# Decoder layer: fixed-point self-attention, cross-attention, gated expert mixture

A Trainium2 kernel in raw Bass, and a series of changes to it. Each change is traced through the code, then its result is given.

Each engine runs its own instruction stream, and semaphores alone order them. Self-attention loops over eight head pairs and four batches. Its outputs are projected on PE for two token ranges, and `attention_out` on DVE turns each projection into `x1` and normalised `xn`, and for the first range also writes query rows. In cross-attention PE fills numbered slots in `pair[n % 2]` and raises `slot_full`, while DVE reads each slot and raises `slot_done`. Pool splits each group's row maxima into three bf16 parts, PE transposes them, and sync loads them into `qstack` as shift rows. After `LEAD` pairs of chunks, score tiles, ACT exponentials and value products are interleaved with the remaining chunks, and eight experts are then summed into `acc`.

## The inputs

The reference program's inputs, by name, type and shape:

~~~text
x: float32 [4, 256, 128]
ctx_1024: float32 [4, 1601, 128]
mask_Bx1xSxS2_ff0: float32 [4, 1, 256, 1601]
L0_attn_w_qkv: float32 [3072, 128]
L0_attn_w_proj: float32 [128, 1024]
L0_attn_b_proj: float32 [128]
L0_xattn_wo_w: float32 [128, 128]
L0_xattn_wo_b: float32 [128]
L0_ffn_Wgate: float32 [128, 8]
L0_ffn_bgate: float32 [8]
L0_ffn_W1: float32 [8, 128, 256]
L0_ffn_b1: float32 [8, 256]
L0_ffn_W2: float32 [8, 128, 256]
L0_ffn_b2: float32 [8, 256]
L0_ffn_Wg: float32 [8, 256, 256]
L0_ffn_bg: float32 [8, 256]
L0_ffn_Wl: float32 [8, 256, 256]
L0_ffn_bl: float32 [8, 256]
L0_ffn_W3: float32 [8, 256, 128]
L0_ffn_b3: float32 [8, 128]
~~~

## The kernel

This version passes the check below. Parts that the changes do not touch are left out, as marked.

~~~python
import concourse.bass as bass
from concourse import mybir
from contextlib import ExitStack
F32 = mybir.dt.float32
BF16 = mybir.dt.bfloat16
I16 = mybir.dt.int16
U32 = mybir.dt.uint32
ALU = mybir.AluOpType
ACT = mybir.ActivationFunctionType
AX = mybir.AxisListType
RMAX = bass.bass_isa.ReduceOp.max
B, S, D = 4, 256, 128
T = B * S
NT = T // 128
S2 = 1601
KT = (S2 + 127) // 128
KFULL = S2 // 128
KTAIL = S2 - KFULL * 128
H, DH = 16, 64
HP = H // 2
XD = D // H
HG = H // 4
NE, FF = 8, 256
NG = 2 * HG
FXP = 4096.0
NUDGE = 1.0 + 2.0 ** -22
LN_EPS = 1e-5
LOWEST = -3.0e38
MAGIC = 1.5 * 2.0 ** 23
OUT_TILES = ((0, S // 128), (S // 128, NT))
FFN_TILES = ((0, NT - S // 128), (NT - S // 128, NT))
PRODUCTS = ((0, 0), (1, 0), (2, 0), (0, 1), (1, 1), (0, 2), (1, 2))
KROWS = 8 * 7
SHIFT = KROWS
SROWS = KROWS + 3
BURST = 12
GROUPS = B * HG
STEPS = KT * GROUPS
PAIRS = STEPS
CHUNK = 512
REST = S2 - 3 * CHUNK
LEAD = 22
SETTLED = 4
FINISH = (4, 7, 9)
def event_of(n):
    return 2 * (n // 3) + (n % 3 == 2)
EVENTS = event_of(2 * STEPS - 1) + 1
def halves(e):
    return (3 * (e // 2) + 2,) if e % 2 else (3 * (e // 2), 3 * (e // 2) + 1)
def pairs_at(e):
    return range(LEAD + 3 * e // 4, LEAD + 3 * (e + 1) // 4)
def maxima_after(p):
    s, late = divmod(p - (KT - 1) - SETTLED, KT)
    return s if late == 0 and 0 <= s < GROUPS else None
def finish_at(e):
    for b in range(B - 1):
        late = e - event_of(2 * KT * HG * (b + 1) - 1)
        if late in FINISH:
            return b, FINISH.index(late)
    return None
def slot_table():
    order = []
    def pair_of_chunks(p):
        if p < PAIRS:
            order.append(("chunks", p))
        if maxima_after(p) is not None:
            order.append(("maxima", maxima_after(p)))
    for p in range(LEAD):
        pair_of_chunks(p)
    for e in range(EVENTS):
        for p in pairs_at(e):
            pair_of_chunks(p)
        if finish_at(e):
            order.append(("finish",) + finish_at(e))
    order += [("finish", B - 1, piece) for piece in range(3)]
    return {key: n for n, key in enumerate(order)}
SLOT = slot_table()
QUERIES_AT = KT + SETTLED - 1
X2_AT = event_of(2 * (KT * (GROUPS - 2) + KT - 2))
class Chain:
    def __init__(self, eng, sem):
        self.eng, self.sem, self.base, self.n = eng, sem, 0, 0
    def step(self, ins):
        self.n += 1
        ins.then_inc(self.sem, 1)
        self.eng.wait_ge(self.sem, self.base + self.n)
    def later(self, ins):
        self.n += 1
        ins.then_inc(self.sem, 1)
    def join(self):
        self.eng.wait_ge(self.sem, self.base + self.n)
    def repetition(self, start, i, steps):
        self.base, self.n = start + i * steps, 0
    def after(self, start, repetitions, steps):
        assert self.n == steps, (self.n, steps)
        self.base, self.n = start + repetitions * steps, 0
def wait(eng, semaphore, value):
    if not isinstance(value, int) or value > 0:
        eng.wait_ge(semaphore, value)
def settle(eng, tally, i):
    if not isinstance(i, int):
        eng.sem_inc(tally, 1)
def batch_of(hp, b, steps):
    n = b + steps
    return (hp, n) if 0 <= n < B else (hp + 1, n - B) if n >= B else (hp - 1, n + B)
def repeat(eng, count, body):
    body(0)
    with eng.Fori(1, count - 1) as i:
        body(i)
    body(count - 1)
def decoder_layer(nc, x, ctx_in, mask, w_qkv, w_proj, b_proj, wo_w, wo_b, Wgate, bgate,
                  W1, b1, W2, b2, Wg, bg, Wl, bl, W3, b3, out):
    stack = ExitStack()
    with stack:
        def sb(name, shape, dt=F32):
            return stack.enter_context(nc.sbuf_tensor(name, shape, dt))
        def sem(name):
            return stack.enter_context(nc.semaphore(name))
# ... lines 119 to 166 left out
        mask_sb = sb("mask_sb", [128, 2, S2])
        v_nat = mask_sb[:, :, :].rearrange("p t k -> p (t k)")[:, 0:KT * D].rearrange("p (t d) -> p t d", t=KT)
        v_next = sb("v_next", [128, KT, D])
        VW = XD + 1
        v_aug = sb("v_aug", [128, KT, H * VW + 32 - VW])
        wpT = sb("wpT", [128, HP, D])
        region_k = sb("region_k", [128, 8 * S2])
# ... lines 174 to 177 left out
        at = 0
        def cut(region, size):
            nonlocal at
            at += size
            return region[:, at - size:at]
        qf = cut(region_p, T)
        kf = cut(region_p, T)
# ... lines 185 to 195 left out
        pT = cut(region_p, 2 * 3 * CHUNK).rearrange("p (u c) -> p u c", u=2)
        v_odd = cut(region_p, KT * (H * VW + 32 - VW)).rearrange("p (t c) -> p t c", t=KT)
        xoT = cut(region_p, HG * S).rearrange("p (g q) -> p g q", g=HG)
        cnat = cut(region_p, 2 * D).rearrange("p (t d) -> p t d", t=2)
# ... lines 200 to 213 left out
        region_g = sb("region_g", [128, HP * T])
        oT = region_g[:, :].rearrange("p (h t) -> p h t", h=HP)
        at = 0
        w1_sb = cut(region_g, 2 * FF).rearrange("p (u f) -> p u f", u=2)
# ... lines 218 to 224 left out
        pair = [stack.enter_context(nc.psum_tensor(f"pair{i}", [128, 1024], F32)) for i in range(4)]
        st_bank = (pair[2][:, 0:512], pair[2][:, 512:1024], pair[3][:, 0:512])
        def qkv_home(hp, c):
            return pair[(2, 0, 1)[c]] if isinstance(hp, int) and hp == 0 else pair[2]
        kimg = nc.dram_tensor("kimg", (B, 128, HP, S2), BF16, kind="Internal").ap()
# ... lines 230 to 277 left out
        proj_mm = sem("proj_mm")
        x1_made = sem("x1_made")
        qpads_made = sem("qpads_made")
        qhigh_made = sem("qhigh_made")
# ... lines 282 to 322 left out
        CTX_ORDER = (2, 3, 0, 1)
        ctx_home = (v_nat, v_next, v_nat, v_next)
        def ctx_load(eng, b, home, signal):
            eng.dma_start(home[:, 0:KFULL, :],
                          ctx_in[b, 0:KFULL * 128, :].rearrange("(t p) d -> p t d", p=128)).then_inc(signal, 16)
            eng.dma_start(home[0:KTAIL, KFULL, :], ctx_in[b, KFULL * 128:S2, :]).then_inc(signal, 16)
        def expert_load(sp, e, u):
            sp.dma_start(w1_sb[:, u, :], W1[e]).then_inc(wexp_loaded[u], 16)
            sp.dma_start(w2_sb[:, u, :], W2[e]).then_inc(wexp_loaded[u], 16)
            sp.dma_start(wg_sb[:, u, :, :], Wg[e].rearrange("(k p) f -> p k f", p=128)).then_inc(wexp_loaded[u], 16)
            sp.dma_start(wl_sb[:, u, :, :], Wl[e].rearrange("(k p) f -> p k f", p=128)).then_inc(wexp_loaded[u], 16)
            sp.dma_start(w3_sb[:, u, :, :], W3[e].rearrange("(k p) f -> p k f", p=128)).then_inc(wexp_loaded[u], 16)
        @block.sync
        def _(sp):
# ... lines 337 to 341 left out
            for a in range(2):
                sp.dma_start(xo[:, :].rearrange("o (g a e) -> o a g e", g=HG, a=2)[:, a, :, :],
                             wo_w.rearrange("o (a g e) -> o a g e", a=2, g=HG)[:, a, :, :]).then_inc(small_loaded, 16)
            for n, v in enumerate((b1, b2, bg, bl)):
                sp.dma_start(bias_nat[16 * n:16 * n + 16, :], v.rearrange("e (h f) -> (e h) f", h=2)).then_inc(small_loaded, 16)
            sp.dma_start(bproj_bc[:, :], b_proj.partition_broadcast(128)).then_inc(small_loaded, 16)
            sp.dma_start(wob_bc[:, :], wo_b.partition_broadcast(128)).then_inc(small_loaded, 16)
            sp.dma_start(bgate_bc[:, :], bgate.partition_broadcast(128)).then_inc(small_loaded, 16)
            sp.dma_start(wgate[:, :], Wgate).then_inc(small_loaded, 16)
            sp.dma_start(b3_sb[:, :], b3).then_inc(small_loaded, 16)
            def weights_load(hp):
                sp.wait_ge(w_T, hp)
                sp.dma_start(wnat[:, :, :], w_rows[bass.ds(hp * 128, 128), :, :]).then_inc(wnat_loaded, 16)
            def image_store(k):
                sp.wait_ge(kparts_made, k + 1)
                for p, (i, j) in enumerate(PRODUCTS):
                    for a in range(2):
                        sp.dma_start(kimg[CTX_ORDER[k], 64 * a + 8 * p:64 * a + 8 * p + 8, :, :].rearrange("d h k -> h d k"),
                                     kparts[64 * a:64 * a + 64, k % 2, j, :]).then_inc(kimg_written[k % 2], 16)
            for k in range(2, 4):
                sp.wait_ge(ctx_T, 2 * (k - 1))
                ctx_load(sp, CTX_ORDER[k], ctx_home[k], ctx_loaded[k % 2])
                if k == 2:
                    weights_load(1)
                    image_store(0)
            weights_load(2)
            image_store(1)
            weights_load(3)
            image_store(2)
            image_store(3)
            for hp in range(4, HP):
                weights_load(hp)
            def ones_load(u):
                for a in range(2):
                    sp.dma_start(kstack[64 * a + SHIFT:64 * a + SROWS, u, :, :],
                                 ones.unsqueeze(1).broadcast_to([SROWS - SHIFT, HP, S2])).then_inc(ones_loaded, 16)
            for k in range(2):
                sp.wait_ge(kimg_written[k], 448)
            sp.wait_ge(ones_made, 1)
            ones_load(0)
            ones_load(1)
            def shift_load(s):
                b, g = divmod(s, HG)
                sp.wait_ge(slot_done, SLOT["maxima", s] + 1)
                for a in range(2):
                    sp.dma_start(qstack[b][64 * a + SHIFT:64 * a + SROWS, 2 * g:2 * g + 2, :].rearrange("i j q -> i (j q)"),
                                 nmT[12 * a:12 * a + 12, s % 2, :]).then_inc(shift_loaded, 16)
            for s in range(GROUPS):
                shift_load(s)
                b, g = divmod(s, HG)
                if s >= GROUPS - 2:
                    expert_load(sp, s - (GROUPS - 2), s - (GROUPS - 2))
            with sp.Fori(1, NE // 2) as r:
                for u in range(2):
                    sp.wait_ge(y_mm, 4 * r - 2 + 2 * u)
                    expert_load(sp, 2 * r + u, u)
            sp.wait_ge(y_added, 2 * NE)
            sp.dma_start(out_tiles, acc[:, :, :]).then_inc(out_written, 16)
            sp.wait_ge(out_written, 16)
        @block.gpsimd
        def _(pool):
            chain = Chain(pool, pool_step)
# ... lines 404 to 421 left out
            def move_values(nat, home, signal):
                for rows, tiles in ((128, slice(0, KFULL)), (KTAIL, slice(KFULL, KT))):
                    dst = home[0:rows, tiles, 0:H * VW].rearrange("p t (h c) -> p t h c", h=H)
                    src = nat[0:rows, tiles, :].rearrange("p t (h c) -> p t h c", h=H)
                    pool.tensor_copy(dst[:, :, :, 0:XD], src).then_inc(signal, 1)
# ... lines 427 to 433 left out
            def keys_load(b):
                for a in range(2):
                    pool.dma_start(kstack[64 * a:64 * a + KROWS, b % 2, :, :],
                                   kimg[b, 64 * a:64 * a + KROWS, :, :]).then_inc(keys_loaded[b % 2], 16)
            def probe_load(u, slot):
                pool.dma_start(mask_sb[:, slot, :], mask_tiles[u // 2, u % 2]).then_inc(probe_loaded[slot], 16)
# ... lines 440 to 448 left out
            def mask_load(b):
                for t in range(2):
                    pool.dma_start(masks[b % 2][:, t, :], mask_tiles[b, t]).then_inc(mask_loaded[t], 16)
            pool.wait_ge(probe_made, NT)
            mask_load(0)
            pool.wait_ge(o_made, B * HP)
            pool.memset(qnat_0.rearrange("p t h (a r) -> p (t h) a r", a=2)[:, :, :, KROWS:64], 0.0).then_inc(qpads_made, 1)
            pool.wait_ge(proj_mm, 2)
            pool.memset(qnat_123.rearrange("p t h (a r) -> p (t h) a r", a=2)[:, :, :, KROWS:64], 0.0).then_inc(qpads_made, 1)
            pool.wait_ge(any_made, 1)
            pool.partition_all_reduce(mask_flag[:, :], mask_any[:, :], 128, RMAX).then_inc(flag_made, 1)
            def mask_clamp(b, t):
                pool.wait_ge(mask_loaded[t], 16 * (b + 1))
                tile = masks[b % 2][:, t, :]
                pool.tensor_scalar(tile, tile, LOWEST, None, ALU.max).then_inc(mclamp_made, 1)
            def split_maxima(s):
                pool.wait_ge(nmax_made, s + 1)
                if s >= 2:
                    pool.wait_ge(slot_done, SLOT["maxima", s - 2] + 1)
                part = nparts[:, s % 2, :].rearrange("p (a i r) -> p a i r", a=2, i=3)
                src, rest = (home[:, s % 2, :].rearrange("p (a r) -> p a r", a=2) for home in (nmax, nrest))
                chain.step(pool.tensor_copy(part[:, :, 0, :], src))
                chain.step(pool.tensor_tensor(rest, src, part[:, :, 0, :], ALU.subtract))
                chain.step(pool.tensor_copy(part[:, :, 1, :], rest))
                chain.step(pool.tensor_tensor(rest, rest, part[:, :, 1, :], ALU.subtract))
                pool.tensor_copy(part[:, :, 2, :], rest).then_inc(nparts_made, 1)
            for t in range(2):
                mask_clamp(0, t)
            pool.wait_ge(xn_made, 3)
            xn_later = xn[:, 2:NT, :].rearrange("p t (h a d) -> p (t h) a d", a=2, d=XD)
            qn_later = qnat_123.rearrange("p t h (a r) -> p (t h) a r", a=2)
            def rows_of(p):
                return qn_later[:, :, :, 8 * p:8 * p + 8]
            chain.step(pool.tensor_copy(rows_of(0), xn_later))
            chain.step(pool.tensor_tensor(xn_later, xn_later, rows_of(0), ALU.subtract))
            pool.tensor_copy(rows_of(3), rows_of(0)).then_inc(qnat_made[1], 1)
            pool.tensor_copy(rows_of(5), rows_of(0)).then_inc(qnat_made[1], 1)
            chain.step(pool.tensor_copy(rows_of(1), xn_later))
            chain.step(pool.tensor_tensor(xn_later, xn_later, rows_of(1), ALU.subtract))
            pool.tensor_copy(rows_of(4), rows_of(1)).then_inc(qnat_made[1], 1)
            pool.tensor_copy(rows_of(6), rows_of(1)).then_inc(qnat_made[1], 1)
            pool.tensor_copy(rows_of(2), xn_later).then_inc(qnat_made[1], 1)
            split_maxima(0)
            pool.wait_ge(x1_made, 2)
            mask_load(1)
            pool.memset(v_odd, 1.0).then_inc(v_odd_set, 1)
            pool.wait_ge(v_odd_set, 1)
            pool.wait_ge(ctx_loaded[1], 64)
            for s in range(1, GROUPS):
                split_maxima(s)
                b, g = divmod(s, HG)
                if 1 <= b < B - 1 and g == 0:
                    pool.wait_ge(st_mm, event_of(2 * KT * HG * b - 1) + 1)
                    keys_load(b + 1)
                    mask_load(b + 1)
                if b + 1 < B and g in (1, 2):
                    mask_clamp(b + 1, g - 1)
                if b + 1 < B and g == 2:
                    if b:
                        pool.wait_ge(v_loaded, 32 * b)
                        pool.wait_ge(xpv_mm, KT * HG * b)
                    move_values(v_next, v_heads[(b + 1) % 2], v_moved)
                    if b + 2 < B:
                        pool.wait_ge(v_moved, 2 * (b + 2))
                        ctx_load(pool, b + 2, v_next, v_loaded)
        @block.tensor
        def _(pe):
            pe.wait_ge(ident_made, 1)
# ... lines 517 to 521 left out
            def ctx_transposes(k, pairs):
                pe.wait_ge(ctx_loaded[k % 2], 32 * (k // 2 + 1))
                for half, tiles in enumerate((range(0, 8), range(8, KT))):
                    if k:
                        pe.wait_ge(ctxT_made, 2 * k + half)
# ... lines 527 to 532 left out
            def xn_transposes(n, home, tiles):
                pe.wait_ge(xn_made, n)
                for i, t in enumerate(range(*tiles)):
                    last = pe.transpose(home[:, i * 128:(i + 1) * 128], xn[:, t, :], ident[:, :])
                last.then_inc(xn_T, 1)
# ... lines 538 to 543 left out
            def weights_T(hp):
                pe.wait_ge(wnat_loaded, 16 * (hp + 1))
                if isinstance(hp, int) and hp == 0:
                    pe.wait_ge(smallT_made, 2)
                for c in range(3):
                    last = pe.transpose(pair[3][:, c * 128:(c + 1) * 128], wnat[:, c, :], ident[:, :])
                last.then_inc(w_T, 1)
# ... lines 551 to 628 left out
                    attn_transposes(hp, b)
                    if first and b:
                        ctx_transposes(b, (2, 2))
            repeat(pe, HP, head_pair)
            attn_values(HP - 1, B - 1)
            def queries_T(b, home):
                if b == 0:
                    pe.wait_ge(qnat_made[0], 5)
                    pe.wait_ge(qpads_made, 1)
                else:
                    pe.wait_ge(qnat_made[1], 5)
                    pe.wait_ge(qpads_made, 2)
                wait(pe, qstack_made, b - 1)
                for t in range(2):
                    for h in range(HP):
                        c = h * S + t * 128
                        last = pe.transpose(home[:, :].bitcast(BF16)[:, c:c + 128],
                                            qnat_0[:, t, h, :] if b == 0 else qnat_123[:, 2 * (b - 1) + t, h, :], identb[:, :])
                last.then_inc(q_T, 1)
            pe.wait_ge(o_made, B * HP)
            for c, tiles in enumerate(OUT_TILES):
                for i, t in enumerate(range(*tiles)):
                    if c and t == NT - 1:
                        queries_T(0, pair[2])
                    for n in range(HP):
                        last = pe.matmul(pair[1 - c][:, i * 128:(i + 1) * 128], oT[:, n, t * 128:(t + 1) * 128],
                                         wpT[:, n, :], start=(n == 0), stop=(n == HP - 1))
                last.then_inc(proj_mm, 1)
            def burst(bank):
                for _ in range(BURST):
                    pe.matmul(bank.rearrange("k (j q) -> k j q", j=4), identb[:, :],
                              identb[:, :].unsqueeze(1).broadcast_to([128, 4, 128]), start=True, stop=True)
            def chunks(p, masked):
                n, (s, c), home = SLOT["chunks", p], divmod(p, KT), pair[SLOT["chunks", p] % 2]
                b, g = divmod(s, HG)
                if g == 0 and c == 0:
                    pe.wait_ge(keys_loaded[b % 2], 32 * (b // 2 + 1))
                    pe.wait_ge(qstack_made, b + 1)
                    if masked:
                        pe.wait_ge(mclamp_made, 2 * b + 2)
                wait(pe, slot_done, n - 1)
                def one(a, r, at, k0, size):
                    j, q = divmod(r, 2)
                    out_ = home[:, a * 512 + at:a * 512 + at + size]
                    last = pe.matmul(out_, qstack[b][64 * a:64 * a + KROWS, 2 * g + j, q * 128:(q + 1) * 128],
                                     kstack[64 * a:64 * a + KROWS, b % 2, 2 * g + j, k0:k0 + size], start=True, stop=True)
                    if masked:
                        last = pe.matmul(out_, ident[:, :], masks[b % 2][:, q, k0:k0 + size], start=False, stop=True,
                                         skip_group_check=True)
                    return last
                if c < KT - 1:
                    for a in range(2):
                        last = one(a, c // 3, 0, c % 3 * CHUNK, CHUNK)
# ... lines 682 to 686 left out
            def maxima_T(s):
                n = SLOT["maxima", s]
                pe.wait_ge(nparts_made, s + 1)
                wait(pe, slot_done, n - 1)
                pe.transpose(pair[n % 2][:, :].bitcast(BF16)[0:24, 0:128], nparts[:, s % 2, :], identb[:, :]).then_inc(slot_full, 1)
            def pair_of_chunks(p, masked):
                if p < PAIRS:
                    chunks(p, masked)
                if maxima_after(p) is not None:
                    maxima_T(maxima_after(p))
            def tile_scores(e, masked):
                wait(pe, expt_made, e - 1)
                for n in halves(e):
                    s, t = divmod(n // 2, KT)
                    if t == 0:
                        if s == 0:
                            pe.wait_ge(ones_loaded, 64)
                        pe.wait_ge(shift_loaded, 32 * (s + 1))
                for j in range(2):
                    for n in halves(e):
                        (s, t), a = divmod(n // 2, KT), n % 2
                        b, g = divmod(s, HG)
                        rows = 128 if t < KFULL else KTAIL
# ... lines 710 to 720 left out
            def tile_values(m):
                s, t = divmod(m, KT)
                b, g = divmod(s, HG)
                rows = 128 if t < KFULL else KTAIL
# ... lines 725 to 729 left out
                for j in range(2):
                    for a in range(2):
                        n, h = 2 * m + a, 2 * a + j
                        c, k = VW * (HP * a + 2 * g + j), n % 3 * CHUNK + j * S
                        last = pe.matmul(pair[3][32 * h:32 * h + 32, 512 + s % 2 * S:512 + (s % 2 + 1) * S],
                                         v_heads[b % 2][0:rows, t, c:c + 32], pT[0:rows, n // 3 % 2, k:k + S],
                                         start=(t == 0), stop=(t == KT - 1))
                last.then_inc(xpv_mm, 1)
            def finish_tiles(b, piece, home):
# ... lines 739 to 757 left out
                    last.then_inc(slot_full, 1)
            def cross_attention(masked):
                for p in range(LEAD):
                    pair_of_chunks(p, masked)
                    if p == QUERIES_AT:
                        for b in range(1, B):
                            queries_T(b, pair[2 + (b + 1) % 2])
                pe.wait_ge(qstack_made, B)
                burst(st_bank[2])
                tile_scores(0, masked)
                for e in range(EVENTS + 1):
                    if e + 1 < EVENTS:
                        tile_scores(e + 1, masked)
                    for m in range(STEPS):
                        if event_of(2 * m + 1) == e - 1:
                            tile_values(m)
                    if e < EVENTS:
                        for p in pairs_at(e):
                            pair_of_chunks(p, masked)
                        if finish_at(e):
                            b, piece = finish_at(e)
                            finish_tiles(b, piece, pair[SLOT["finish", b, piece] % 2])
                    if e == X2_AT + 4:
                        pe.wait_ge(slot_done, SLOT["maxima", GROUPS - 1] + 1)
                        xn_transposes(4, pair[0], FFN_TILES[0])
            pe.wait_ge(x1_made, 2)
            pe.wait_ge(flag_made, 1)
            flag = pe.value_load(mask_flag[0:1, :].bitcast(U32))
            with pe.If(flag == 0):
                cross_attention(False)
            with pe.Else():
                cross_attention(True)
            def up(m, f, u, c, r):
                if c == 0 and f == 0:
                    pe.wait_ge(wexp_loaded[u], 80 * (r + 1))
                wait(pe, z_made, 2 * m + f - 1)
                for n, w in enumerate((w1_sb, w2_sb)):
                    last = pe.matmul(pair[f][:, n * 512:(n + 1) * 512], w[:, u, f * 128:(f + 1) * 128],
                                     xnT[:, c * 512:(c + 1) * 512], start=True, stop=True)
                last.then_inc(up_mm, 1)
            def gate_linear(m, half, u, c):
                pe.wait_ge(z_made, 2 * m + 2)
                wait(pe, ogl_made, 2 * m + half)
                for n, w in enumerate((wg_sb, wl_sb)):
                    for f in range(2):
                        last = pe.matmul(pair[2][:, n * 512:(n + 1) * 512], w[:, u, f, half * 128:(half + 1) * 128],
                                         zed[:, c, f, :], start=(f == 0), stop=(f == 1))
                last.then_inc(gl_mm, 1)
            def down(m, u, c):
                pe.wait_ge(ogl_made, 2 * m + 2)
                wait(pe, y_added, m - 1)
# ... lines 809 to 826 left out
            def weights_transposes():
                pe.wait_ge(comb_made, 1)
                pe.wait_ge(z_made, 4 * NE - 1)
                for t in range(NT):
                    last = pe.transpose(pair[0][0:NE, t * 128:(t + 1) * 128], comb[:, :, t], ident[:, :])
                last.then_inc(comb_T, 1)
            def down_bias():
                pe.wait_ge(combT_made, 1)
                for t in range(NT):
                    last = pe.matmul(pair[1][:, t * 128:(t + 1) * 128], combT[:, t, :], b3_sb[:, :], start=True, stop=True)
                last.then_inc(b3_mm, 1)
# ... lines 838 to 856 left out
        def _(act):
            act.wait_ge(wproj_T, 1)
            act.activation(wpT[:, :, :].rearrange("p h d -> p (h d)"), pair[3][:, :], ACT.Copy).then_inc(wpT_made, 1)
            def ctx_move(k, pairs):
                for half, size in enumerate((1024, S2 - 1024)):
                    act.wait_ge(ctx_T, 2 * k + half + 1)
                    act.activation(ctxT[:, k, half * 1024:half * 1024 + size], pair[pairs[half]][:, 0:size],
                                   ACT.Copy).then_inc(ctxT_made, 1)
            def std_of(n, tiles=(0, NT)):
                act.wait_ge(var_made, n)
                act.activation(std[:, slice(*tiles)], var_eps[:, slice(*tiles)], ACT.Sqrt).then_inc(std_made, 1)
            def xn_move(n, home, src):
                act.wait_ge(xn_T, n)
                act.activation(home, src, ACT.Copy).then_inc(xnT_made, 1)
# ... lines 871 to 876 left out
            def weights_move(hp):
                act.wait_ge(w_T, hp + 1)
                wait(act, qkv_mm, 3 * hp)
                act.activation(wT[:, :], pair[3][:, 0:384], ACT.Copy).then_inc(wT_made, 1)
            def round_qkv(hp, c):
                act.wait_ge(qkv_mm, 3 * hp + c + 1)
                wait(act, qkv_made, 3 * hp + c - 2)
                act.activation(qkv16[:, c, :], qkv_home(hp, c)[:, :], ACT.Copy, scale=FXP * NUDGE, bias=-0.5).then_inc(qkv_rounded, 1)
            def round_dots(hp, b):
                s = B * hp + b
                act.wait_ge(dots_mm, s + 1)
                wait(act, dots_made, s - 1)
                act.activation(dot16[:, b % 2, :], pair[0][:, :], ACT.Copy,
                               scale=NUDGE * DH ** -0.5 / FXP, bias=-0.5).then_inc(dots_rounded, 1)
# ... lines 891 to 898 left out
            def attn_move(hp, b):
                s = B * hp + b
                act.wait_ge(attn_T, s + 1)
                wait(act, pv_mm, s)
                act.activation(attnT, pair[1][:, :], ACT.Copy).then_inc(attnT_made, 1)
            def mask_probe(u, slot):
                act.wait_ge(probe_loaded[slot], 16 * (u + 1) if slot == 0 else 16)
                column = mask_hi[:, u:u + 1] if isinstance(u, int) else mask_hi[:, bass.ds(u, 1)]
                act.activation(mask_sb[:, slot, :], mask_sb[:, slot, :], ACT.Abs, accum_out=column).then_inc(probe_made, 1)
# ... lines 908 to 934 left out
            def queries_move(b):
                if b == 2:
                    act.wait_ge(ones_loaded, 64)
                act.wait_ge(q_T, b + 1)
                home = pair[2 + (b + 1) % 2 if b else 2]
                act.activation(qstack[b], home[:, :].bitcast(BF16).rearrange("p (h q) -> p h q", h=HP), ACT.Copy).then_inc(qstack_made, 1)
            def rows_of(p):
                return qnat_0.rearrange("p t h (a r) -> p (t h) a r", a=2)[:, :, :, 8 * p:8 * p + 8]
# ... lines 943 to 954 left out
            def tile_exp(e):
                first, last = halves(e)[0], halves(e)[-1]
                rows = 128 if first // 2 % KT < KFULL or last // 2 % KT < KFULL else KTAIL
                k, size = first % 3 * CHUNK, CHUNK * (last + 1 - first)
                act.wait_ge(st_mm, e + 1)
                wait(act, xpv_mm, (last - 6) // 2 + 1)
                home = pair[2] if e % 2 == 0 else st_bank[2]
                act.activation(pT[0:rows, first // 3 % 2, k:k + size], home[0:rows, 0:size], ACT.Exp).then_inc(expt_made, 1)
            def group_move(s):
                act.wait_ge(xpv_mm, KT * (s + 1))
                if s >= HG:
                    act.wait_ge(slot_full, SLOT["finish", s // HG - 1, 0] + 1)
                act.activation(xoT[:, s % HG, :], pair[3][:, 512 + s % 2 * S:512 + (s % 2 + 1) * S], ACT.Copy).then_inc(xoT_made, 1)
            for e in range(EVENTS):
                tile_exp(e)
                for s in range(GROUPS - 1):
                    if e == event_of(2 * KT * (s + 1) - 1) + 1:
                        group_move(s)
                if e == X2_AT:
# ... lines 974 to 976 left out
            def up_bias(m, f, e):
                wait(act, z_made, 2 * m + f - 1)
                act.wait_ge(up_mm, 2 * m + f + 1)
                bias = bias_T[:, bass.ds(2 * e + f, 1)]
                settle(act, act_tally, m)
                act.activation(x1s[:, f, :], pair[f][:, 0:512], ACT.Identity,
                               bias=bias).then_inc(x1s_made, 1)
# ... lines 984 to 1014 left out
        def _(dve):
            chain = Chain(dve, dve_step)
            def layer_norm(n, src, tiles=(0, NT)):
# ... lines 1018 to 1032 left out
                last.then_inc(xn_made, 1)
            def truncate(out_, floor16):
                return dve.scalar_tensor_tensor(out_, floor16, 0.0, floor16, ALU.is_lt, ALU.add)
            dve.wait_ge(x_loaded, 16)
            layer_norm(1, x_in)
# ... lines 1038 to 1048 left out
            def make_dots(hp, b):
                s = B * hp + b
                dve.wait_ge(dots_rounded, s + 1)
                wait(dve, exp_made, s - 1)
                truncate(dotf[:, b % 2, :], dot16[:, b % 2, :]).then_inc(dots_made, 1)
# ... lines 1054 to 1064 left out
            def make_o(hp, b):
# ... lines 1066 to 1069 left out
                dve.wait_ge(o_rounded, s + 1)
                home = oT[:, hp, b * S:(b + 1) * S] if isinstance(hp, int) else \
                    region_g[:, bass.ds(hp * T + b * S, S)]
                truncate(home, o16[:, :]).then_inc(o_made, 1)
# ... lines 1074 to 1076 left out
            start, steps = chain.base + chain.n, 3 * B
            def head_pair(hp):
                chain.repetition(start, hp, steps)
                first, last = (isinstance(hp, int) and hp == end for end in (0, HP - 1))
                for b in range(B):
                    if b + 1 < B or not last:
                        make_dots(*batch_of(hp, b, 1))
                    make_attn(hp, b)
                    if b == 1 and not last:
                        make_qkv(hp + 1, 0)
                    if b or not first:
                        make_o(*batch_of(hp, b, -1))
                    if b == 1 and not last:
                        make_qkv(hp + 1, 1)
                    if b == 0 and not first:
                        make_qkv(hp, 2)
            repeat(dve, HP, head_pair)
            chain.after(start, HP, steps)
            make_o(HP - 1, B - 1)
            def attention_out(c):
                tiles = slice(*OUT_TILES[c])
                tokens = slice(128 * tiles.start, 128 * tiles.stop)
                count, size = tiles.stop - tiles.start, tokens.stop - tokens.start
                floor16 = qkv16[:, 0, tokens].rearrange("p (t d) -> p t d", t=count)
                dve.wait_ge(proj_mm, c + 1)
                chain.step(dve.scalar_tensor_tensor(floor16, pair[1 - c][:, 0:size].rearrange("p (t d) -> p t d", t=count),
                                                    NUDGE, bproj_fx[:, :].unsqueeze(1).broadcast_to([128, count, D]),
                                                    ALU.mult, ALU.add))
                chain.step(truncate(xn[:, tiles, :], floor16))
                dve.scalar_tensor_tensor(x1[:, tiles, :], xn[:, tiles, :], 1.0 / FXP, x_in[:, tiles, :], ALU.mult,
                                         ALU.add).then_inc(x1_made, 1)
                dve.wait_ge(x1_made, c + 1)
                layer_norm(2 + c, x1, OUT_TILES[c])
                if c:
                    return
                xn_0 = xn[:, tiles, :].rearrange("p t (h a d) -> p (t h) a d", a=2, d=XD)
                def rows_of(p):
                    return qnat_0.rearrange("p t h (a r) -> p (t h) a r", a=2)[:, :, :, 8 * p:8 * p + 8]
                dve.wait_ge(xn_made, 2)
                dve.tensor_copy(rows_of(0), xn_0).then_inc(qhigh_made, 1)
                dve.wait_ge(qhigh_made, 1)
                chain.step(dve.tensor_tensor(xn_0, xn_0, rows_of(0), ALU.subtract))
                dve.tensor_copy(rows_of(1), xn_0).then_inc(qmid_made, 1)
                dve.wait_ge(qmid_made, 1)
                chain.step(dve.tensor_tensor(xn_0, xn_0, rows_of(1), ALU.subtract))
                dve.tensor_copy(rows_of(2), xn_0).then_inc(qnat_made[0], 1)
            dve.wait_ge(probe_made, NT)
            dve.tensor_reduce(mask_any[:, :], mask_hi[:, :], AX.X, ALU.max,
                              apply_absolute_value=True).then_inc(any_made, 1)
            attention_out(0)
            attention_out(1)
            def chunk_maxima(p):
                n, (s, c) = SLOT["chunks", p], divmod(p, KT)
                if c == 0:
                    wait(dve, nmax_made, s - 1)
                both = pair[n % 2][:, :].rearrange("p (a k) -> p a k", a=2)
                units = smax[:, s % 2, :, :].rearrange("p (a r) c -> p a r c", a=2)
                dve.wait_ge(slot_full, n + 1)
                if c < KT - 1:
                    dve.tensor_reduce(units[:, :, c // 3, c % 3], both, AX.X, ALU.max).then_inc(slot_done, 1)
                else:
                    dve.tensor_reduce(units[:, :, :, 3], both[:, :, 0:4 * REST].rearrange("p a (r k) -> p a r k", r=4),
                                      AX.X, ALU.max).then_inc(slot_done, 1)
                    dve.wait_ge(slot_done, n + 1)
                    wait(dve, nparts_made, s - 1)
                    dve.tensor_reduce(nmax[:, s % 2, :], smax[:, s % 2, :, :], AX.X, ALU.max, negate=True).then_inc(nmax_made, 1)
            def maxima_move(s):
                n = SLOT["maxima", s]
                wait(dve, shift_loaded, 32 * (s - 1))
                dve.wait_ge(slot_full, n + 1)
                dve.tensor_copy(nmT[:, s % 2, :], pair[n % 2][:, :].bitcast(BF16)[0:24, 0:128]).then_inc(slot_done, 1)
            def pair_of_chunks(p):
                if p < PAIRS:
                    chunk_maxima(p)
                if maxima_after(p) is not None:
                    maxima_move(maxima_after(p))
            def finish_tiles(b, piece, home):
                n = SLOT["finish", b, piece]
                if piece == 0:
                    dve.wait_ge(slot_full, n + 1)
                    heads = home[:, :].rearrange("p (t h c) -> p t h c", t=2, h=H)
                    chain.step(dve.reciprocal(rsum_x[:, :, :], heads[:, :, :, XD]))
                    dve.tensor_tensor(cnat.rearrange("p t (h c) -> p t h c", h=H), heads[:, :, :, 0:XD],
                                      rsum_x[:, :, :].unsqueeze(3).broadcast_to([128, 2, H, XD]), ALU.mult).then_inc(slot_done, 1)
                elif piece == 1:
                    dve.wait_ge(slot_full, n + 1)
                    dve.tensor_copy(cT, home[:, 0:S]).then_inc(slot_done, 1)
                else:
                    dve.wait_ge(slot_full, n + 1)
                    wait(dve, x2_made, b)
                    dve.tensor_tensor(xo2, home[:, 0:S].rearrange("p (t d) -> p t d", t=2),
                                      wob_bc[:, :].unsqueeze(1).broadcast_to([128, 2, D]), ALU.add).then_inc(slot_done, 1)
                    dve.wait_ge(slot_done, n + 1)
                    dve.scalar_tensor_tensor(acc[:, 2 * b:2 * b + 2, :], xo2, 0.0, x1[:, 2 * b:2 * b + 2, :], ALU.max,
                                             ALU.add).then_inc(x2_made, 1)
            for p in range(LEAD):
                pair_of_chunks(p)
            for e in range(EVENTS):
                for p in pairs_at(e):
                    pair_of_chunks(p)
                if finish_at(e):
                    b, piece = finish_at(e)
                    finish_tiles(b, piece, pair[SLOT["finish", b, piece] % 2])
                if e == X2_AT:
                    dve.wait_ge(x2_made, B - 1)
                    layer_norm(4, acc, FFN_TILES[0])
            def zed_of(m, f, e, c):
                dve.wait_ge(x1s_made, 2 * m + f + 1)
                wait(dve, gl_mm, 2 * m - 2)
                dve.scalar_tensor_tensor(zed[:, c, f, :], pair[f][:, 512:1024], bias_T[:, bass.ds(16 + 2 * e + f, 1)],
                                         x1s[:, f, :], ALU.add, ALU.mult).then_inc(z_made, 1)
            def ogl_of(m, half, e, c):
                dve.wait_ge(silu_made, 2 * m + half + 1)
                wait(dve, y_mm, m - 1)
                dve.scalar_tensor_tensor(ogl[:, c, half, :], pair[2][:, 512:1024], bias_T[:, bass.ds(48 + 2 * e + half, 1)],
                                         silu[:, half, :], ALU.add, ALU.mult).then_inc(ogl_made, 1)
            def add_expert(m, e, c):
                dve.wait_ge(y_mm, m + 1)
                wait(dve, y_added, m - 1)
                weight = comb[:, :, :].rearrange("p e t -> p (e t)")
                for t in range(4):
                    last = dve.scalar_tensor_tensor(acc[:, 4 * c + t, :], pair[3][:, c * 512 + t * 128:c * 512 + (t + 1) * 128],
                                                    weight[:, bass.ds(e * NT + 4 * c + t, 1)], acc[:, 4 * c + t, :],
                                                    ALU.mult, ALU.add)
                last.then_inc(y_added, 1)
# ... lines 1202 to 1253 left out
_INS = ['x', 'ctx_1024', 'mask_Bx1xSxS2_ff0', 'L0_attn_w_qkv', 'L0_attn_w_proj', 'L0_attn_b_proj',
        'L0_xattn_wo_w', 'L0_xattn_wo_b', 'L0_ffn_Wgate', 'L0_ffn_bgate', 'L0_ffn_W1', 'L0_ffn_b1',
        'L0_ffn_W2', 'L0_ffn_b2', 'L0_ffn_Wg', 'L0_ffn_bg', 'L0_ffn_Wl', 'L0_ffn_bl', 'L0_ffn_W3', 'L0_ffn_b3']
def kernel(**inputs):
    import numpy as _np
    import concourse.bacc as _bacc
    from concourse import mybir as _mybir
    from concourse.bass_utils import run_bass_kernel_spmd as _run
    nc = _bacc.Bacc("TRN2", target_bir_lowering=False, num_devices=1)
    arrays, args = {}, []
    for name in _INS:
        a = _np.ascontiguousarray(inputs[name])
        arrays[f"in_{name}"] = a
        args.append(nc.dram_tensor(f"in_{name}", a.shape, _mybir.dt.from_np(a.dtype), kind="ExternalInput").ap())
    out = nc.dram_tensor("out", (4, 256, 128), _mybir.dt.float32, kind="ExternalOutput").ap()
# ... lines 1269 to 1272 left out
~~~

## The check

Each version is built for the chip and then run in the instruction-level simulator with its race detector on. The run must end, and the outputs must be finite and agree with the reference within bounds. A version can fail by a data race (a PSUM bank conflict among them), a semaphore race, a deadlock, NaN or inf, wrong values, a read of memory that it has not written, or a refusal by the build. The simulator fills memory that was never written with NaN and refuses most reads of bytes that still belong to an earlier tile.

## Change 1, to the kernel above

This one passes the check and is taken as given; some later changes start from it.

~~~diff
--- before.py
+++ after.py
@@ -364,17 +364,14 @@
                 if k == 2:
                     weights_load(1)
                     image_store(0)
-            weights_load(2)
-            image_store(1)
-            weights_load(3)
-            image_store(2)
-            image_store(3)
-            for hp in range(4, HP):
-                weights_load(hp)
             def ones_load(u):
                 for a in range(2):
                     sp.dma_start(kstack[64 * a + SHIFT:64 * a + SROWS, u, :, :],
                                  ones.unsqueeze(1).broadcast_to([SROWS - SHIFT, HP, S2])).then_inc(ones_loaded, 16)
+            for k in range(1, 4):
+                image_store(k)
+            with sp.Fori(2, HP) as hp:
+                weights_load(hp)
             for k in range(2):
                 sp.wait_ge(kimg_written[k], 448)
             sp.wait_ge(ones_made, 1)
@@ -474,6 +471,7 @@
                 pool.tensor_copy(part[:, :, 2, :], rest).then_inc(nparts_made, 1)
             for t in range(2):
                 mask_clamp(0, t)
+            split_maxima(0)
             pool.wait_ge(xn_made, 3)
             xn_later = xn[:, 2:NT, :].rearrange("p t (h a d) -> p (t h) a d", a=2, d=XD)
             qn_later = qnat_123.rearrange("p t h (a r) -> p (t h) a r", a=2)
@@ -488,7 +486,6 @@
             pool.tensor_copy(rows_of(4), rows_of(1)).then_inc(qnat_made[1], 1)
             pool.tensor_copy(rows_of(6), rows_of(1)).then_inc(qnat_made[1], 1)
             pool.tensor_copy(rows_of(2), xn_later).then_inc(qnat_made[1], 1)
-            split_maxima(0)
             pool.wait_ge(x1_made, 2)
             mask_load(1)
             pool.memset(v_odd, 1.0).then_inc(v_odd_set, 1)
@@ -651,7 +648,7 @@
                     if c and t == NT - 1:
                         queries_T(0, pair[2])
                     for n in range(HP):
-                        last = pe.matmul(pair[1 - c][:, i * 128:(i + 1) * 128], oT[:, n, t * 128:(t + 1) * 128],
+                        last = pe.matmul(pair[1 + 2 * c][:, i * 128:(i + 1) * 128], oT[:, n, t * 128:(t + 1) * 128],
                                          wpT[:, n, :], start=(n == 0), stop=(n == HP - 1))
                 last.then_inc(proj_mm, 1)
             def burst(bank):
@@ -780,7 +777,7 @@
                     if e == X2_AT + 4:
                         pe.wait_ge(slot_done, SLOT["maxima", GROUPS - 1] + 1)
                         xn_transposes(4, pair[0], FFN_TILES[0])
-            pe.wait_ge(x1_made, 2)
+            pe.wait_ge(x1_made, 1)
             pe.wait_ge(flag_made, 1)
             flag = pe.value_load(mask_flag[0:1, :].bitcast(U32))
             with pe.If(flag == 0):
@@ -1099,7 +1096,7 @@
                 count, size = tiles.stop - tiles.start, tokens.stop - tokens.start
                 floor16 = qkv16[:, 0, tokens].rearrange("p (t d) -> p t d", t=count)
                 dve.wait_ge(proj_mm, c + 1)
-                chain.step(dve.scalar_tensor_tensor(floor16, pair[1 - c][:, 0:size].rearrange("p (t d) -> p t d", t=count),
+                chain.step(dve.scalar_tensor_tensor(floor16, pair[1 + 2 * c][:, 0:size].rearrange("p (t d) -> p t d", t=count),
                                                     NUDGE, bproj_fx[:, :].unsqueeze(1).broadcast_to([128, count, D]),
                                                     ALU.mult, ALU.add))
                 chain.step(truncate(xn[:, tiles, :], floor16))
@@ -1124,7 +1121,6 @@
             dve.tensor_reduce(mask_any[:, :], mask_hi[:, :], AX.X, ALU.max,
                               apply_absolute_value=True).then_inc(any_made, 1)
             attention_out(0)
-            attention_out(1)
             def chunk_maxima(p):
                 n, (s, c) = SLOT["chunks", p], divmod(p, KT)
                 if c == 0:
@@ -1171,6 +1167,8 @@
                                              ALU.add).then_inc(x2_made, 1)
             for p in range(LEAD):
                 pair_of_chunks(p)
+                if p == KT - 1:
+                    attention_out(1)
             for e in range(EVENTS):
                 for p in pairs_at(e):
                     pair_of_chunks(p)
~~~

## Change 2, on top of change 1

~~~diff
--- before.py
+++ after.py
@@ -75,7 +75,7 @@
     order += [("finish", B - 1, piece) for piece in range(3)]
     return {key: n for n, key in enumerate(order)}
 SLOT = slot_table()
-QUERIES_AT = KT + SETTLED - 1
+QUERIES_AT = LEAD - 1
 X2_AT = event_of(2 * (KT * (GROUPS - 2) + KT - 2))
 class Chain:
     def __init__(self, eng, sem):
@@ -471,7 +471,6 @@
                 pool.tensor_copy(part[:, :, 2, :], rest).then_inc(nparts_made, 1)
             for t in range(2):
                 mask_clamp(0, t)
-            split_maxima(0)
             pool.wait_ge(xn_made, 3)
             xn_later = xn[:, 2:NT, :].rearrange("p t (h a d) -> p (t h) a d", a=2, d=XD)
             qn_later = qnat_123.rearrange("p t h (a r) -> p (t h) a r", a=2)
@@ -486,6 +485,7 @@
             pool.tensor_copy(rows_of(4), rows_of(1)).then_inc(qnat_made[1], 1)
             pool.tensor_copy(rows_of(6), rows_of(1)).then_inc(qnat_made[1], 1)
             pool.tensor_copy(rows_of(2), xn_later).then_inc(qnat_made[1], 1)
+            split_maxima(0)
             pool.wait_ge(x1_made, 2)
             mask_load(1)
             pool.memset(v_odd, 1.0).then_inc(v_odd_set, 1)
@@ -648,7 +648,7 @@
                     if c and t == NT - 1:
                         queries_T(0, pair[2])
                     for n in range(HP):
-                        last = pe.matmul(pair[1 + 2 * c][:, i * 128:(i + 1) * 128], oT[:, n, t * 128:(t + 1) * 128],
+                        last = pe.matmul(pair[1 - c][:, i * 128:(i + 1) * 128], oT[:, n, t * 128:(t + 1) * 128],
                                          wpT[:, n, :], start=(n == 0), stop=(n == HP - 1))
                 last.then_inc(proj_mm, 1)
             def burst(bank):
@@ -777,7 +777,6 @@
                     if e == X2_AT + 4:
                         pe.wait_ge(slot_done, SLOT["maxima", GROUPS - 1] + 1)
                         xn_transposes(4, pair[0], FFN_TILES[0])
-            pe.wait_ge(x1_made, 1)
             pe.wait_ge(flag_made, 1)
             flag = pe.value_load(mask_flag[0:1, :].bitcast(U32))
             with pe.If(flag == 0):
@@ -1096,7 +1095,7 @@
                 count, size = tiles.stop - tiles.start, tokens.stop - tokens.start
                 floor16 = qkv16[:, 0, tokens].rearrange("p (t d) -> p t d", t=count)
                 dve.wait_ge(proj_mm, c + 1)
-                chain.step(dve.scalar_tensor_tensor(floor16, pair[1 + 2 * c][:, 0:size].rearrange("p (t d) -> p t d", t=count),
+                chain.step(dve.scalar_tensor_tensor(floor16, pair[1 - c][:, 0:size].rearrange("p (t d) -> p t d", t=count),
                                                     NUDGE, bproj_fx[:, :].unsqueeze(1).broadcast_to([128, count, D]),
                                                     ALU.mult, ALU.add))
                 chain.step(truncate(xn[:, tiles, :], floor16))
~~~

The change puts the second projection back in pair[0] and split_maxima(0) back after the query copies, sets QUERIES_AT to LEAD - 1, and drops PE's x1_made wait, leaving attention_out(1) in the LEAD loop. Two things are to be checked: whether maxima_T(0) can get nparts_made without a circular wait, and whether pair[0] keeps the projection until attention_out(1) reads it.

maxima_T(0) is slot 17 and awaits `nparts_made` 1. Pool raises it in `split_maxima(0)`, now behind `xn_made` 3, which `attention_out(1)` raises after chunk_maxima(12). That call needs `proj_mm` 2, raised before `cross_attention`, and chunks(12) stands ahead of maxima_T(0) on PE. Nothing in that chain waits for slot 17, so there is no circle here.

The second projection goes to columns 0 to 767 of `pair[0]`. PE no longer waits on `x1_made`, and chunks(0), slot 0, writes `pair[0]`. Slots 2, 4, ..., 12 write it again before `attention_out(1)` runs, so the projection is already lost; as both sides are PE writes, those overwrites are not the race. The read follows chunk_maxima(12) on DVE. chunks(14), slot 14, also writes `pair[0]` and waits for `slot_done` 13, which chunk_maxima(12) raises before the read is issued. No later signal of DVE is awaited, so PE's write and DVE's read use the same bank and partitions unordered. That is a data race, on top of reading scores in place of the projection.

Verdict: it fails with a data race.

Result: the version failed with a data race.

~~~text
PsumBankConflict: PSUM bank conflict (core 0): PE WRITE(pair0) and the earlier DVE READ(pair0) both use PSUM bank 0, partitions 0-31, and nothing orders them: the earlier instruction is DVE instruction #403 and engine PE is only synchronized with DVE instructions through #401. Two engines may not access one 2048-byte PSUM bank within the same 32-partition quadrant at the same time, reads included and whether or not their bytes overlap (here partitions 0-127 on DVE and 0-127 on PE): the bank is one single-ported RAM per partition and the hardware does not arbitrate. On trn2 the NEFF runs to completion and NRT reports TRAINIUM_NC_ERROR_TYPE_PSUM_COLLISION (NRT_EXEC_COMPLETED_WITH_ERR, code 1004), a colliding read can return corrupted data and a colliding Activation or DVE write is mostly dropped; measured for every pairing of a PE write, an Activation read or write and a DVE read or write in one block, clean across quadrants and across banks. Order the two with a semaphore wait, or put them on different banks. (neuron-cc's scheduler fences such pairs, in a pass concourse does not run; Tile serializes the accesses to each PSUM bank.)
[cut]
~~~

## Change 3, on top of change 1

~~~diff
--- before.py
+++ after.py
@@ -471,7 +471,6 @@
                 pool.tensor_copy(part[:, :, 2, :], rest).then_inc(nparts_made, 1)
             for t in range(2):
                 mask_clamp(0, t)
-            split_maxima(0)
             pool.wait_ge(xn_made, 3)
             xn_later = xn[:, 2:NT, :].rearrange("p t (h a d) -> p (t h) a d", a=2, d=XD)
             qn_later = qnat_123.rearrange("p t h (a r) -> p (t h) a r", a=2)
@@ -486,6 +485,7 @@
             pool.tensor_copy(rows_of(4), rows_of(1)).then_inc(qnat_made[1], 1)
             pool.tensor_copy(rows_of(6), rows_of(1)).then_inc(qnat_made[1], 1)
             pool.tensor_copy(rows_of(2), xn_later).then_inc(qnat_made[1], 1)
+            split_maxima(0)
             pool.wait_ge(x1_made, 2)
             mask_load(1)
             pool.memset(v_odd, 1.0).then_inc(v_odd_set, 1)
@@ -648,7 +648,7 @@
                     if c and t == NT - 1:
                         queries_T(0, pair[2])
                     for n in range(HP):
-                        last = pe.matmul(pair[1 + 2 * c][:, i * 128:(i + 1) * 128], oT[:, n, t * 128:(t + 1) * 128],
+                        last = pe.matmul(pair[1 - c][:, i * 128:(i + 1) * 128], oT[:, n, t * 128:(t + 1) * 128],
                                          wpT[:, n, :], start=(n == 0), stop=(n == HP - 1))
                 last.then_inc(proj_mm, 1)
             def burst(bank):
@@ -777,7 +777,7 @@
                     if e == X2_AT + 4:
                         pe.wait_ge(slot_done, SLOT["maxima", GROUPS - 1] + 1)
                         xn_transposes(4, pair[0], FFN_TILES[0])
-            pe.wait_ge(x1_made, 1)
+            pe.wait_ge(x1_made, 2)
             pe.wait_ge(flag_made, 1)
             flag = pe.value_load(mask_flag[0:1, :].bitcast(U32))
             with pe.If(flag == 0):
@@ -1096,7 +1096,7 @@
                 count, size = tiles.stop - tiles.start, tokens.stop - tokens.start
                 floor16 = qkv16[:, 0, tokens].rearrange("p (t d) -> p t d", t=count)
                 dve.wait_ge(proj_mm, c + 1)
-                chain.step(dve.scalar_tensor_tensor(floor16, pair[1 + 2 * c][:, 0:size].rearrange("p (t d) -> p t d", t=count),
+                chain.step(dve.scalar_tensor_tensor(floor16, pair[1 - c][:, 0:size].rearrange("p (t d) -> p t d", t=count),
                                                     NUDGE, bproj_fx[:, :].unsqueeze(1).broadcast_to([128, count, D]),
                                                     ALU.mult, ALU.add))
                 chain.step(truncate(xn[:, tiles, :], floor16))
@@ -1121,6 +1121,7 @@
             dve.tensor_reduce(mask_any[:, :], mask_hi[:, :], AX.X, ALU.max,
                               apply_absolute_value=True).then_inc(any_made, 1)
             attention_out(0)
+            attention_out(1)
             def chunk_maxima(p):
                 n, (s, c) = SLOT["chunks", p], divmod(p, KT)
                 if c == 0:
@@ -1167,8 +1168,6 @@
                                              ALU.add).then_inc(x2_made, 1)
             for p in range(LEAD):
                 pair_of_chunks(p)
-                if p == KT - 1:
-                    attention_out(1)
             for e in range(EVENTS):
                 for p in pairs_at(e):
                     pair_of_chunks(p)
~~~

The change restores the earlier placement of split_maxima(0), attention_out(1), the projection banks and the x1_made wait of 2, and keeps the reordered image stores and looped weight loads on sync. Two things are to be checked: whether image_store(1) to image_store(3) can finish before weights_load(2) without a circular wait, and whether both projections in pair[1 - c] are read before chunks overwrite them.

`image_store(1)` to `image_store(3)` await `kparts_made` 2, 3 and 4. PE transposes contexts 1 to 3 under `if first and b:`, all in trip 0 of `head_pair`, and sync has issued the last context load before these stores. `weights_load(1)` also precedes them, and DVE's trip 0 calls `make_qkv` only for head pair 1. The images thus wait on nothing that `weights_load(2)` brings. Each image adds 14 × 16 = 224 to its semaphore, so two reach the awaited 448. `Fori(2, HP)` then loads hp 2 to 7, each behind `w_T` at hp.

The projections fill `pair[1]`, columns 0 to 255, and `pair[0]`, columns 0 to 767. `attention_out(0)` and `attention_out(1)` both run before the LEAD loop and await `proj_mm` 1 and 2. Each reads its projection in a `chain.step`, which holds DVE until the read is done, and raises `x1_made` afterwards. PE awaits `x1_made` 2 before chunks(0) in `pair[0]` and chunks(1) in `pair[1]`. Between them queries_T(0) writes only `pair[2]`. Both projections are read before any chunk overwrites them.

Verdict: it passes the check.

Result: the version passed the check.

## Change 4, on top of change 1

~~~diff
--- before.py
+++ after.py
@@ -75,7 +75,7 @@
     order += [("finish", B - 1, piece) for piece in range(3)]
     return {key: n for n, key in enumerate(order)}
 SLOT = slot_table()
-QUERIES_AT = KT + SETTLED - 1
+QUERIES_AT = LEAD - 1
 X2_AT = event_of(2 * (KT * (GROUPS - 2) + KT - 2))
 class Chain:
     def __init__(self, eng, sem):
@@ -777,7 +777,6 @@
                     if e == X2_AT + 4:
                         pe.wait_ge(slot_done, SLOT["maxima", GROUPS - 1] + 1)
                         xn_transposes(4, pair[0], FFN_TILES[0])
-            pe.wait_ge(x1_made, 1)
             pe.wait_ge(flag_made, 1)
             flag = pe.value_load(mask_flag[0:1, :].bitcast(U32))
             with pe.If(flag == 0):
~~~

The change moves the later queries_T calls to the end of the LEAD loop and removes PE's wait on x1_made before cross_attention. Two things are to be checked: whether the remaining waits order attention_out(0)'s read of pair[1] before the chunks that overwrite it, and whether no chunks call before the moved queries_T needs qstack[1] to qstack[3].

The first projection lies in `pair[1]`, which chunks(1) is the first to overwrite. Before `cross_attention`, inside the second projection, PE runs queries_T(0), which awaits `qnat_made[0]` 5. That counts the query rows built from the `xn` of `attention_out(0)`; DVE's own increment, on `rows_of(2)`, is the last instruction of that call. The read of `pair[1]` is a `chain.step` at its start, and DVE waits there for completion. PE therefore passes queries_T(0) only after the read, and the wait for `x1_made` 1 added nothing. `pair[0]` holds no projection here.

The LEAD loop covers p = 0 to 21. With KT = 13 these are groups s = 0 and 1, and `divmod(s, HG)` gives b = 0, so every chunk reads `qstack[0]`. `qstack[1]` is first read at s = 4, p = 52, behind `pe.wait_ge(qstack_made, B)`. The moved queries_T calls await `qnat_made[1]` 5, which follows `attention_out(1)` at p = 12 on DVE, so the projection in `pair[3]` is read before queries_T(2) writes there.

Verdict: it passes the check.

Result: the version passed the check.

## Change 5, on top of change 4

~~~diff
--- before.py
+++ after.py
@@ -486,6 +486,7 @@
             pool.tensor_copy(rows_of(4), rows_of(1)).then_inc(qnat_made[1], 1)
             pool.tensor_copy(rows_of(6), rows_of(1)).then_inc(qnat_made[1], 1)
             pool.tensor_copy(rows_of(2), xn_later).then_inc(qnat_made[1], 1)
+            split_maxima(0)
             pool.wait_ge(x1_made, 2)
             mask_load(1)
             pool.memset(v_odd, 1.0).then_inc(v_odd_set, 1)
@@ -777,6 +778,7 @@
                     if e == X2_AT + 4:
                         pe.wait_ge(slot_done, SLOT["maxima", GROUPS - 1] + 1)
                         xn_transposes(4, pair[0], FFN_TILES[0])
+            pe.wait_ge(x1_made, 1)
             pe.wait_ge(flag_made, 1)
             flag = pe.value_load(mask_flag[0:1, :].bitcast(U32))
             with pe.If(flag == 0):
~~~

The change adds a call of split_maxima(0) on Pool after the query copies, keeping the earlier call, and puts back PE's wait for x1_made to reach 1. Two things are to be checked: whether maxima_T(0)'s read of nparts[:, 0, :] is ordered against every write of it, and whether nparts_made reaches s + 1 only once the parts of group s are written.

maxima_T(0) is slot 17, issued after chunks(16), and its transpose reads all 24 columns of `nparts[:, 0, :]`. It awaits `nparts_made` 1, which the earlier call of `split_maxima(0)` raises, so that call's writes come first. The added call writes `part[:, :, 0, :]` of the same half again. Ahead of it stand `xn_made` 3, raised by `attention_out(1)` after chunk_maxima(12), the query copies, and `nmax_made` 1, raised in chunk_maxima(12). All of these carry PE's progress only through slot 12. The wait on `slot_done` is under `if s >= 2:` and is not emitted for s = 0. Pool's second write is therefore unordered with PE's read in slot 17, a race on `nparts`. PE's `x1_made` 1 concerns `attention_out(0)` and orders nothing here.

The two calls also bring `nparts_made` to 2 from group 0 alone, so maxima_T(1), after p = 29, can read `nparts[:, 1, :]` too early. That fault comes 13 pairs later. The repeat stores equal values, so on a chip only this miscount would do harm.

Verdict: it fails with a data race.

Result: the version failed with a data race.

~~~text
RaceCondition: Single-core race (core 0)
WRITE(nparts) without proper synchronization with prior op READ(nparts) which is PE instruction #823, but this WRITE is only synchronized with PE instructions through #814.
Prior Instruction I-1206 :  PE Matmult wait:S[slot_done]>=16 out=[dt.bfloat16@pair1_set:[[2048, 24], [1, 128]]] in=[dt.bfloat16@identb_set:[[128, 128], [1, 128]], dt.bfloat16@nparts_set:[[48, 128], [1, 24]]] start_tensor_calc=True stop_tensor_calc=True is_transpose=True tile_size=(128, 32) tile_position=(0, 0)  update:S[slot_full]++1
Current Instruction I-381 :  PL TensorCopy wait:S[nmax_made]>=1 out=[dt.bfloat16@nparts_set:[[48, 128], [12, 2], [1, 4]]] in=[dt.float32@nmax_set:[[16, 128], [1, 8]]]  update:S[pool_step]++1
~~~
